# A change to a kernel

A Trainium2 kernel in Tile for eight cores. Each change is traced through the code before it is run; then its result is given, and at the end why.

## The inputs

From the reference program:

~~~python
kernel_name = 'mk_seq_postln_d1_jaxref_r4_859797'
~~~

The reference program's inputs, by name, type and shape, before any split over the cores:

~~~text
L0_attn_x: bfloat16 [2, 1024, 512]
L0_attn_Wq: bfloat16 [512, 512]
L0_attn_bq: bfloat16 [512]
L0_attn_Wk: bfloat16 [128, 512]
L0_attn_bk: bfloat16 [128]
L0_attn_Wv: bfloat16 [128, 512]
L0_attn_bv: bfloat16 [128]
L0_attn_Wo: bfloat16 [512, 512]
L0_attn_bo: bfloat16 [512]
L0_ffn_gate_w: bfloat16 [1408, 512]
L0_ffn_up_w: bfloat16 [1408, 512]
L0_ffn_down_w: bfloat16 [512, 1408]
L0_ffn_gate_s: bfloat16 [1408]
L0_ffn_up_s: bfloat16 [1408]
L0_ffn_down_s: bfloat16 [512]
~~~

## The kernel

This version passes the check below.

~~~python
from collections import deque
import numpy as np
import concourse.bass as bass
import concourse.tile as tile
from concourse import mybir
F32 = mybir.dt.float32
BF = mybir.dt.bfloat16
FH = mybir.dt.float16
U32 = mybir.dt.uint32
I32 = mybir.dt.int32
AF = mybir.ActivationFunctionType
OP = mybir.AluOpType
AX = mybir.AxisListType
P = 128
D = 512
INTER = 1408
NI = INTER // P
SEQ = 1024
QW = 0.4
def input_shard_spec():
    return {"L0_attn_x": ("core_a", None, None)}
def _tables():
    inv = 1.0 / 10000.0 ** (np.arange(0, 16, 2, dtype=np.float32) / np.float32(16))
    ang = np.arange(SEQ, dtype=np.float32)[:, None] * inv[None, :].astype(np.float32)
    c = np.concatenate([np.cos(ang), np.cos(ang)], -1)
    s = np.concatenate([-np.sin(ang), np.sin(ang)], -1)
    cs = np.stack([c, s], 1).astype(np.float32)
    rots = []
    for r in range(4):
        t = np.roll(cs, -256 * r, axis=0).reshape(8, P, 2, 16).transpose(1, 0, 2, 3)
        rots.append(t.reshape(P, 256))
    return np.ascontiguousarray(np.stack(rots))
def kernel(tc, ins, outs):
    nc = tc.nc
    x = ins["L0_attn_x"]
    out = outs[0]
    rope_d = nc.inline_tensor(_tables(), name="rope_tab")
    id_d = nc.inline_tensor(np.eye(P, dtype=np.float16), name="ident_tab")
    pid = nc.sync.partition_id()
    blk = pid % 4
    from contextlib import ExitStack
    with ExitStack() as es, nc.allow_low_precision(reason="bf16 and fp16 operands"), nc.allow_non_contiguous_dma(reason="broadcast rows"):
        con = es.enter_context(tc.sbuf_pool(name="con", bufs=1))
        wk = es.enter_context(tc.sbuf_pool(name="wk", bufs=2))
        pp = es.enter_context(tc.sbuf_pool(name="pp", bufs=4))
        ps_s = es.enter_context(tc.psum_pool(name="ps_s", bufs=1))
        ps_o = es.enter_context(tc.psum_pool(name="ps_o", bufs=1))
        ps_m = es.enter_context(tc.psum_pool(name="ps_m", bufs=3))
        wkvT = con.tile([P, 4, 256], BF, name="wkvT")
        wqT = con.tile([P, 4, D], BF, name="wqT")
        woT = con.tile([P, 4, D], BF, name="woT")
        gT = con.tile([P, 4, INTER], BF, name="gT")
        uT = con.tile([P, 4, INTER], BF, name="uT")
        dT = con.tile([P, NI, D], BF, name="dT")
        xT = [con.tile([P, 4, 256], BF, name=f"xT{j}") for j in range(4)]
        xown = con.tile([P, 2, D], BF, name="xown")
        cs = con.tile([P, 8, 2, 16], F32, name="cs")
        idh = con.tile([P, P], FH, name="idh")
        idb = con.tile([P, P], BF, name="idb")
        brow = con.tile([1, 768], BF, name="brow")
        borow = con.tile([1, D], BF, name="borow")
        ones = con.tile([1, P], BF, name="ones")
        warm = con.tile([P, 512], BF, name="warm")
        gs_b = con.tile([P, INTER], BF, name="gs_b")
        us_b = con.tile([P, INTER], BF, name="us_b")
        ds_b = con.tile([P, D], BF, name="ds_b")
        dsh = con.tile([P, D], BF, name="dsh")
        Kn = [con.tile([P, 2, 2, 4, 32], FH, name=f"Kn{u}") for u in range(4)]
        Vn = [con.tile([P, 2, 8, 32], BF, name=f"Vn{u}") for u in range(4)]
        Qn = [con.tile([P, 2, 4, 4, 32], FH, name=f"Qn{t}") for t in range(2)]
        Qt = [con.tile([P, 2, 4, 32], FH, name=f"Qt{t}") for t in range(2)]
        KT = [con.tile([P, 2, 256], FH, name=f"KT{u}") for u in range(4)]
        QT = [[con.tile([P, 4, P], FH, name=f"QT{t}{g}") for g in range(2)] for t in range(2)]
        SUM = con.tile([P, 2, 2, 16], F32, name="SUM")
        onat = [con.tile([P, D], BF, name=f"onat{t}") for t in range(2)]
        n2 = [con.tile([P, 32], F32, name=f"n2_{t}") for t in range(2)]
        top = [con.tile([P, 1], F32, name=f"top_{t}") for t in range(2)]
        oh = [con.tile([P, 32], F32, name=f"oh_{t}") for t in range(2)]
        noh = [con.tile([P, 32], F32, name=f"noh_{t}") for t in range(2)]
        otop = [con.tile([P, D], BF, name=f"otop{t}") for t in range(2)]
        res = [con.tile([P, D], BF, name=f"res{t}") for t in range(2)]
        ms = es.enter_context(tc.manual_schedule())
        nc.scalar.dma_start_transpose(wqT[:], ins["L0_attn_Wq"][:, :])
        nc.scalar.dma_start_transpose(wkvT[:, :, 0:128], ins["L0_attn_Wk"][:, :])
        nc.scalar.dma_start_transpose(wkvT[:, :, 128:256], ins["L0_attn_Wv"][:, :])
        for j in range(4):
            rows = ((blk + j) % 4) * 256
            nc.sync.dma_start_transpose(xT[j][:], x[0, bass.ds(rows, 256), :])
            if j == 0:
                nc.sync.dma_start(cs[:].rearrange("p a b c -> p (a b c)"), rope_d[bass.ds(blk, 1), :, :].rearrange("a p f -> p (a f)"))
        nc.gpsimd.dma_start(brow[0:1, 0:512], ins["L0_attn_bq"][:].unsqueeze(0))
        nc.gpsimd.dma_start(brow[0:1, 512:640], ins["L0_attn_bk"][:].unsqueeze(0))
        nc.gpsimd.dma_start(brow[0:1, 640:768], ins["L0_attn_bv"][:].unsqueeze(0))
        nc.gpsimd.dma_start(idh[:], id_d[:, :])
        nc.gpsimd.dma_start(borow[0:1, :], ins["L0_attn_bo"][:].unsqueeze(0))
        nc.sync.dma_start(xown[:], x[0, bass.ds(blk * 256, 256), :].rearrange("(t p) d -> p t d", p=P))
        nc.sync.dma_start_transpose(gT[:], ins["L0_ffn_gate_w"][:, :])
        nc.sync.dma_start(gs_b[:], ins["L0_ffn_gate_s"][:].unsqueeze(0).to_broadcast([P, INTER]))
        nc.sync.dma_start_transpose(uT[:], ins["L0_ffn_up_w"][:, :])
        nc.sync.dma_start(us_b[:], ins["L0_ffn_up_s"][:].unsqueeze(0).to_broadcast([P, INTER]))
        nc.sync.dma_start_transpose(dT[:], ins["L0_ffn_down_w"][:, :])
        nc.sync.dma_start(ds_b[:], ins["L0_ffn_down_s"][:].unsqueeze(0).to_broadcast([P, D]))
        nc.sync.dma_start_transpose(woT[:], ins["L0_attn_Wo"][:, :])
        nc.vector.memset(warm[:], 1.0)
        nc.vector.memset(ones[:], 1.0)
        nc.vector.memset(Kn[0][:], 0.0)
        nc.vector.memset(Kn[0][:, :, :, :, 16:17], 1.0)
        nc.vector.memset(Qn[0][:], 0.0)
        nc.gpsimd.memset(Vn[0][:], 1.0)
        for u in range(1, 4):
            nc.gpsimd.memset(Kn[u][:], 0.0)
            nc.gpsimd.memset(Kn[u][:, :, :, :, 16:17], 1.0)
            nc.gpsimd.memset(Vn[u][:], 1.0)
        nc.gpsimd.memset(Qt[0][:], 0.0)
        nc.gpsimd.memset(Qn[1][:], 0.0)
        nc.gpsimd.memset(Qt[1][:], 0.0)
        junk = wk.tile([P, 1], BF, name="junk")
        nc.scalar.activation(junk[:], warm[:, 0:1], AF.Exp)
        def kv_mm(u, ps):
            for i in range(2):
                for kt in range(4):
                    nc.tensor.matmul(ps[:, i, :], lhsT=xT[u][:, kt, i * P : (i + 1) * P], rhs=wkvT[:, kt, :], start=(kt == 0), stop=False)
                nc.tensor.matmul(ps[:, i, :], lhsT=ones[0:1, :], rhs=brow[0:1, 512:768], start=False, stop=True)
        def v_copy(u, ps, eng):
            eng(Vn[u][:, :, :, 0:16], ps[:, :, 128:256].rearrange("p t (h d) -> p t h d", d=16))
        def k_rope(u, ps):
            kin = ps[:, :, 0:128].rearrange("p t (h d) -> p t h d", d=16)
            ct = cs[:, 2 * u : 2 * u + 2]
            t1 = wk.tile([P, 2, 8, 16], FH, name="t1")
            t2 = wk.tile([P, 2, 8, 16], FH, name="t2")
            nc.vector.tensor_tensor(t2[:, :, :, 0:8], kin[:, :, :, 8:16], ct[:, :, 1, 0:8].unsqueeze(2).to_broadcast([P, 2, 8, 8]), OP.mult)
            nc.vector.tensor_tensor(t2[:, :, :, 8:16], kin[:, :, :, 0:8], ct[:, :, 1, 8:16].unsqueeze(2).to_broadcast([P, 2, 8, 8]), OP.mult)
            nc.vector.tensor_tensor(t1[:], kin, ct[:, :, 0].unsqueeze(2).to_broadcast([P, 2, 8, 16]), OP.mult)
            kout = Kn[u][:].rearrange("p t g j d -> p t (g j) d")[:, :, :, 0:16]
            nc.vector.tensor_tensor(kout, t1[:], t2[:], OP.add)
        def k_tr(u, pt):
            for gg in range(2):
                for i in range(2):
                    nc.tensor.transpose(pt[:, gg, i, :], Kn[u][:, i, gg].rearrange("p j d -> p (j d)"), idh[:])
        def k_copy(u, pt, eng):
            eng(KT[u][:].rearrange("p g (t k) -> p g t k", k=P), pt)
        def q_mm(t, ps):
            for kt in range(4):
                nc.tensor.matmul(ps, lhsT=xT[0][:, kt, t * P : (t + 1) * P], rhs=wqT[:, kt, :], start=(kt == 0), stop=False)
            nc.tensor.matmul(ps, lhsT=ones[0:1, :], rhs=brow[0:1, 0:512], start=False, stop=True)
        def q_rope(t, ps):
            qin = ps.rearrange("p (h d) -> p h d", d=16)
            t1 = wk.tile([P, 32, 16], FH, name="tq1")
            t2 = wk.tile([P, 32, 16], FH, name="tq2")
            nc.vector.tensor_tensor(t1[:], qin, cs[:, t, 0].unsqueeze(1).to_broadcast([P, 32, 16]), OP.mult)
            nc.vector.tensor_tensor(t2[:, :, 0:8], qin[:, :, 8:16], cs[:, t, 1, 0:8].unsqueeze(1).to_broadcast([P, 32, 8]), OP.mult)
            nc.vector.tensor_tensor(t2[:, :, 8:16], qin[:, :, 0:8], cs[:, t, 1, 8:16].unsqueeze(1).to_broadcast([P, 32, 8]), OP.mult)
            for gg in range(2):
                a = t1[:, gg * 16 : (gg + 1) * 16].rearrange("p (j r) d -> p j r d", r=4)
                b = t2[:, gg * 16 : (gg + 1) * 16].rearrange("p (j r) d -> p j r d", r=4)
                o = Qn[t][:, gg].rearrange("p r j d -> p j r d")[:, :, :, 0:16]
                nc.vector.tensor_tensor(o, a, b, OP.add)
        def qheads(t):
            return Qn[t][:].rearrange("p g r j d -> p (g r j) d")
        def std(v):
            return v.rearrange("p (g j r) -> p g r j", g=2, r=4)
        def q_norm(t, sq):
            nc.vector.tensor_reduce(n2[t][:].rearrange("p (g r j) -> p g j r", g=2, r=4), sq[:].rearrange("p (g j r) d -> p g j r d", g=2, r=4), AX.X, OP.add)
            nc.vector.tensor_reduce(top[t][:], n2[t][:], AX.X, OP.max)
        def q_shift(t):
            ohm = wk.tile([P, 32], F32, name="ohm")
            nc.vector.tensor_scalar(ohm[:], n2[t][:], top[t][:], -30000.0, OP.is_ge, OP.mult)
            b = wk.tile([P, 32], F32, name="sb")
            nc.vector.scalar_tensor_tensor(b[:], n2[t][:], -QW, ohm[:], OP.mult, OP.add)
            nc.vector.tensor_scalar(qheads(t)[:, :, 16:17], b[:].unsqueeze(2), -60000.0, None, OP.max)
        def q_tr(t, gg, pt):
            for r in range(4):
                nc.tensor.transpose(pt[:, r, :], Qn[t][:, gg, r].rearrange("p j d -> p (j d)"), idh[:])
        def q_copy(t, gg, pt, eng):
            eng(QT[t][gg][:], pt)
        def scores(m, h):
            t, gg, c = m // 16, (m // 8) % 2, m % 8
            s = ps_s.tile([P, 2, 512], F32, tag="sa" if h == 0 else "sb", name="pss")
            for i in range(2):
                j = 2 * h + i
                nc.tensor.matmul(
                    s[:, i, :],
                    lhsT=KT[c // 2][32 * j : 32 * j + 32, gg, (c % 2) * P : (c % 2 + 1) * P],
                    rhs=QT[t][gg][32 * j : 32 * j + 32].rearrange("p r q -> p (r q)"),
                    start=True, stop=True,
                )
            e = pp.tile([P, 2, 512], BF, tag="e", name="e")
            nc.scalar.activation(e[:], s[:], AF.Exp, scale=0.25)
            return e
        otile = {}
        obs = {}
        done_top = [False, False]
        def pv(m, ea, eb):
            gg, c = (m // 8) % 2, m % 8
            if c == 0:
                otile[m // 8] = ps_o.tile([P, 512], F32, tag="o", name="pso")
            o = otile[m // 8]
            for j in range(4):
                e = ea if j < 2 else eb
                nc.tensor.matmul(
                    o[32 * j : 32 * j + 32, :],
                    lhsT=Vn[c // 2][:, c % 2, gg * 4 + j, :],
                    rhs=e[:, j % 2, :],
                    start=(c == 0), stop=(c == 7), tile_position=(0, 32 * j), skip_group_check=True,
                )
        def gen_kv(u, ps):
            k_rope(u, ps)
            v_copy(u, ps, nc.vector.tensor_copy)
            yield 1
            pt = ps_m.tile([P, 2, 2, P], FH, tag="m", name="pskt")
            k_tr(u, pt)
            k_copy(u, pt[:], nc.vector.tensor_copy)
            yield 0
        def gen_q1():
            ps = ps_m.tile([P, D], F32, tag="m", name="psq")
            q_mm(1, ps[:])
            q_rope(1, ps[:])
            q = qheads(1)[:, :, 0:16]
            sq = wk.tile([P, 32, 16], F32, name="sq1")
            nc.vector.tensor_tensor(sq[:], q, q, OP.mult)
            nc.vector.tensor_reduce(n2[1][:], sq[:], AX.X, OP.add)
            nc.vector.tensor_reduce(top[1][:], n2[1][:], AX.X, OP.max)
            q_shift(1)
            yield 6
            for gg in range(2):
                pt = ps_m.tile([P, 4, P], FH, tag="m", name="psqt")
                q_tr(1, gg, pt)
                q_copy(1, gg, pt[:], nc.vector.tensor_copy)
                yield 1
        def gen_top(t):
            nc.vector.tensor_scalar(oh[t][:], n2[t][:], top[t][:], None, OP.is_ge)
            nc.vector.tensor_scalar(noh[t][:], oh[t][:], -1.0, 1.0, OP.mult, OP.add)
            q = qheads(t)[:, :, 0:16]
            qm = wk.tile([P, 2, 4, 4, 16], FH, name="qm")
            nc.vector.tensor_tensor(qm[:].rearrange("p g r j d -> p (g r j) d"), q, oh[t][:].unsqueeze(2).to_broadcast([P, 32, 16]), OP.mult)
            for gg in range(2):
                nc.vector.tensor_reduce(Qt[t][:, gg, :, 0:16], qm[:, gg].rearrange("p r j d -> p j d r"), AX.X, OP.add)
            yield 3
            pt = ps_m.tile([P, 2, P], FH, tag="m", name="pstop")
            for gg in range(2):
                nc.tensor.transpose(pt[:, gg, :], Qt[t][:, gg].rearrange("p j d -> p (j d)"), idh[:])
            qtt = wk.tile([P, 2, P], FH, name="qtt")
            nc.vector.tensor_copy(qtt[:], pt[:])
            yield 1
            ps = [ps_m.tile([P, 512], F32, tag="m", name=f"pstops{h}") for h in range(2)]
            mx = wk.tile([P, 2], F32, name="mx")
            for h in range(2):
                for i in range(2):
                    for gg in range(2):
                        nc.tensor.matmul(ps[h][:, i * 256 : (i + 1) * 256], lhsT=qtt[:, gg, :], rhs=KT[2 * h + i][:, gg, :], start=(gg == 0), stop=(gg == 1))
                nc.vector.tensor_reduce(mx[:, h : h + 1], ps[h][:], AX.X, OP.max)
                yield 0
            nm = wk.tile([P, 1], F32, name="nm")
            nc.vector.tensor_scalar(nm[:], mx[:, 0:1], mx[:, 1:2], -0.25, OP.max, OP.mult)
            yield 2
            et = wk.tile([P, 2, 512], BF, name="et")
            for h in range(2):
                nc.scalar.activation(et[:, h, :], ps[h][:], AF.Exp, bias=nm[:], scale=0.25)
            yield 2
            pt = ps_m.tile([P, 8, P], BF, tag="m", name="pset")
            for c in range(8):
                nc.tensor.transpose(pt[:, c, :], et[:, c // 4, (c % 4) * P : (c % 4 + 1) * P], idb[:])
            eT = wk.tile([P, 8, P], BF, name="eT")
            nc.vector.tensor_copy(eT[:], pt[:])
            yield 1
            po = ps_m.tile([P, 8, 32], F32, tag="m", name="psot")
            for c in range(8):
                nc.tensor.matmul(po[:].rearrange("p h d -> p (h d)"), lhsT=eT[:, c, :], rhs=Vn[c // 2][:, c % 2].rearrange("p h d -> p (h d)"), start=(c == 0), stop=(c == 7))
            rt = wk.tile([P, 8], F32, name="rt")
            nc.vector.reciprocal(rt[:], po[:, :, 16])
            ot = wk.tile([P, 8, 16], BF, name="ot")
            nc.vector.tensor_tensor(ot[:], po[:, :, 0:16], rt[:].unsqueeze(2).to_broadcast([P, 8, 16]), OP.mult)
            for gg in range(2):
                a = ot[:, gg * 4 : gg * 4 + 4].unsqueeze(2).to_broadcast([P, 4, 4, 16])
                w = oh[t][:, gg * 16 : gg * 16 + 16].rearrange("p (r j) -> p j r", r=4).unsqueeze(3).to_broadcast([P, 4, 4, 16])
                nc.vector.tensor_tensor(otop[t][:, gg * 256 : (gg + 1) * 256].rearrange("p (j r d) -> p j r d", r=4, d=16), a, w, OP.mult)
            done_top[t] = True
            yield 0
        def gen_fin(t, gg):
            ob = obs[t * 2 + gg]
            yield 1
            while not done_top[t]:
                yield None
            pt = ps_m.tile([P, 4, 4, 32], BF, tag="m", name="psob")
            for r in range(4):
                nc.tensor.transpose(pt[:, r].rearrange("p j d -> p (j d)"), ob[:, r * P : (r + 1) * P], idb[:])
            nc.vector.tensor_copy(SUM[:, t, gg, :].rearrange("p (r j) -> p r j", r=4), pt[:, :, :, 16])
            rec = wk.tile([P, 16], F32, name="rec")
            nc.vector.tensor_scalar(rec[:], SUM[:, t, gg, :], 1e-35, None, OP.max)
            nc.vector.reciprocal(rec[:], rec[:])
            rc2 = wk.tile([P, 16], F32, name="rc2")
            nc.vector.tensor_tensor(rc2[:], rec[:], noh[t][:, gg * 16 : gg * 16 + 16], OP.mult)
            ov_ = onat[t][:, gg * 256 : (gg + 1) * 256]
            nc.vector.tensor_tensor(
                ov_.rearrange("p (j r d) -> p r j d", r=4, d=16), pt[:, :, :, 0:16],
                rc2[:].rearrange("p (r j) -> p r j", r=4).unsqueeze(3).to_broadcast([P, 4, 4, 16]), OP.mult)
            nc.vector.tensor_tensor(ov_, ov_, otop[t][:, gg * 256 : (gg + 1) * 256], OP.add)
            yield 0
        def rsqrt(v):
            b = wk.tile([P, 1], U32, name="rs_b")
            nc.vector.tensor_scalar(b[:], v.bitcast(U32), 1, None, OP.logical_shift_right)
            y = wk.tile([P, 1], F32, name="rs_y")
            nc.vector.tensor_scalar(y[:].bitcast(I32), b[:].bitcast(I32), -1.0, float(0x5F3759DF), OP.mult, OP.add)
            for _ in range(3):
                a = wk.tile([P, 1], F32, name="rs_a")
                nc.vector.tensor_scalar(a[:], y[:], y[:], v, OP.mult, OP.mult)
                nc.vector.tensor_scalar(a[:], a[:], -0.5, 1.5, OP.mult, OP.add)
                y2 = wk.tile([P, 1], F32, name="rs_y")
                nc.vector.tensor_scalar(y2[:], y[:], a[:], None, OP.mult)
                y = y2
            return y
        def lnorm(dst, z):
            st = wk.tile([P, 6], F32, name="st")
            nc.vector.bn_stats(st[:], z)
            mv = wk.tile([P, 2], F32, name="mv")
            nc.vector.bn_aggr(mv[:], st[:])
            v = wk.tile([P, 1], F32, name="v")
            nc.vector.tensor_scalar(v[:], mv[:, 1:2], 1e-5, None, OP.add)
            y = rsqrt(v[:])
            nc.vector.tensor_scalar(dst, z, mv[:, 0:1], y[:], OP.subtract, OP.mult)
        def trans4(dst, src):
            pt = ps_m.tile([P, 4, P], BF, tag="m", name="pst4")
            for kt in range(4):
                nc.tensor.transpose(pt[:, kt, :], src[:, kt * P : (kt + 1) * P], idb[:])
            nc.vector.tensor_copy(dst, pt[:])
        def gen_post(t):
            oT = wk.tile([P, 4, P], BF, name="oT")
            trans4(oT[:], onat[t])
            yield 1
            ps = ps_m.tile([P, D], F32, tag="m", name="psy")
            nc.tensor.matmul(ps[:], lhsT=ones[0:1, :], rhs=borow[0:1, :], start=True, stop=False)
            for kt in range(4):
                nc.tensor.matmul(ps[:], lhsT=oT[:, kt, :], rhs=woT[:, kt, :], start=False, stop=(kt == 3))
                if kt == 1:
                    yield 0
            z = wk.tile([P, D], F32, name="z")
            nc.vector.tensor_tensor(z[:], ps[:], xown[:, t, :], OP.add)
            x1 = wk.tile([P, D], BF, name="x1")
            lnorm(x1[:], z[:])
            yield 6
            x1T = wk.tile([P, 4, P], BF, name="x1T")
            trans4(x1T[:], x1)
            yield 1
            hT = wk.tile([P, NI, P], BF, name="hT")
            pend = None
            for i0 in range(0, NI, 4):
                n = min(4, NI - i0)
                pg = ps_m.tile([P, 4, P], F32, tag="m", name="psg")
                pu = ps_m.tile([P, 4, P], F32, tag="m", name="psu")
                for (pw, w) in ((pg, gT), (pu, uT)):
                    for i in range(n):
                        for kt in range(4):
                            nc.tensor.matmul(pw[:, i, :], lhsT=w[:, kt, (i0 + i) * P : (i0 + i + 1) * P], rhs=x1T[:, kt, :], start=(kt == 0), stop=(kt == 3))
                        if i % 2 == 1 or i == n - 1:
                            if pw is pu and i == 1:
                                th = wk.tile([P, 4, P], F32, name="th")
                                nc.scalar.activation(th[:, 0:n], pg[:, 0:n], AF.Tanh, scale=0.5)
                                sg = wk.tile([P, 4, P], F32, name="sg")
                                nc.vector.scalar_tensor_tensor(sg[:, 0:n], th[:, 0:n], 1.0, pg[:, 0:n], OP.add, OP.mult)
                            if pw is pu and i == n - 1:
                                nc.vector.tensor_tensor(hT[:, i0 : i0 + n, :], sg[:, 0:n], pu[:, 0:n], OP.mult)
                            yield 0
            pf = ps_m.tile([P, D], F32, tag="m", name="psf")
            for i in range(NI):
                nc.tensor.matmul(pf[:], lhsT=hT[:, i, :], rhs=dT[:, i, :], start=(i == 0), stop=(i == NI - 1))
                if i % 2 == 1:
                    yield 0
            z2 = wk.tile([P, D], F32, name="z")
            nc.vector.tensor_tensor(z2[:], pf[:], x1[:], OP.add)
            lnorm(res[t][:], z2[:])
            yield 0
        def folds():
            for kt in range(4):
                nc.gpsimd.tensor_tensor(gT[:, kt, :], gT[:, kt, :], gs_b[:], OP.mult)
            for kt in range(4):
                nc.gpsimd.tensor_tensor(uT[:, kt, :], uT[:, kt, :], us_b[:], OP.mult)
            nc.gpsimd.tensor_scalar(dsh[:], ds_b[:], 0.5, None, OP.mult)
            for i in range(NI):
                nc.gpsimd.tensor_tensor(dT[:, i, :], dT[:, i, :], dsh[:], OP.mult)
        tb = ps_s.tile([P, 2, 1024], FH, tag="sb", name="pro_b")
        for _ in range(9):
            wt = ps_o.tile([P, 512], F32, tag="o", name="pswarm")
            nc.tensor.matmul(wt[:], lhsT=warm[:, 0:128], rhs=warm[:], start=True, stop=True)
        ta = ps_s.tile([P, 2, 512], F32, tag="sa", name="pro_a")
        psq = ta[:, 0, :]
        pk0 = ta[:, 1, :].rearrange("p (t f) -> p t f", t=2)
        q_mm(0, psq)
        kv_mm(0, pk0)
        pks = {}
        for u in range(1, 4):
            pks[u] = ps_m.tile([P, 2, 256], F32, tag="m", name=f"pskv{u}")
            kv_mm(u, pks[u])
        sq0 = wk.tile([P, 32, 16], F32, name="sq0")
        nc.scalar.activation(sq0[:].rearrange("p h d -> p (h d)"), psq, AF.Square)
        q_rope(0, psq)
        q_norm(0, sq0)
        nc.vector.tensor_copy(idb[:], idh[:])
        k_rope(0, pk0)
        q_shift(0)
        v_copy(0, pk0, nc.scalar.copy)
        ptk = tb[:, 0, 0:512].rearrange("p (g t k) -> p g t k", g=2, t=2)
        ptq = tb[:, 1, 0:512].rearrange("p (r q) -> p r q", r=4)
        k_tr(0, ptk)
        k_copy(0, ptk, nc.scalar.copy)
        q_tr(0, 0, ptq)
        q_copy(0, 0, ptq, nc.vector.tensor_copy)
        ptq1 = ps_o.tile([P, 4, P], FH, tag="o", name="pro_q1")
        q_tr(0, 1, ptq1)
        folds()
        lanes = []
        def slot():
            for l in lanes:
                if l[1] > 0:
                    l[1] -= 1
            for l in lanes:
                if l[1] == 0:
                    n = next(l[0], "end")
                    if n is None:
                        continue
                    if n == "end":
                        lanes.remove(l)
                    else:
                        l[1] = n
                    return
        def chain(*gs):
            for g in gs:
                yield from g
        lanes.append([chain(gen_kv(1, pks[1]), gen_kv(2, pks[2]), gen_kv(3, pks[3]), gen_top(0), gen_q1(), gen_top(1)), 0])
        prev = None
        ea = scores(0, 0)
        eb = scores(0, 1)
        q_copy(0, 1, ptq1[:], nc.vector.tensor_copy)
        for m in range(32):
            slot()
            if m + 1 < 32:
                na = scores(m + 1, 0)
                slot()
                nb = scores(m + 1, 1)
            pv(m, ea, eb)
            if m + 1 < 32:
                ea, eb = na, nb
            if m % 8 == 7:
                t, gg = m // 16, (m // 8) % 2
                ob = wk.tile([P, 512], BF, name="ob")
                nc.vector.tensor_copy(ob[:], otile[m // 8][:])
                obs[m // 8] = ob
                if gg == 0:
                    lanes.append([gen_fin(t, gg), 0])
                else:
                    lanes.append([chain(gen_fin(t, gg), gen_post(t)), 0])
        while lanes:
            slot()
        gath = con.tile([P, 8, 2 * D], BF, name="gath")
        mine = con.tile([P, 2 * D], BF, name="mine")
        for t in range(2):
            nc.vector.tensor_copy(mine[:, t * D : (t + 1) * D], res[t][:])
        from concourse.kernels.custom_comms.mesh import tile_mesh_allgather_device
        tile_mesh_allgather_device(tc, gath[:], mine[:], "R p f -> S p R f", replica_groups=[list(range(8))])
        ov = out.rearrange("b (c t p) d -> p (b c) t d", t=2, p=P)
        for r in range(8):
            nc.sync.dma_start(ov[:, r], gath[:, r, :].rearrange("p (t d) -> p t d", t=2))
~~~

## The check

Each version is built for the chip and then run in the instruction-level simulator with its race detector on. The run must end, and the outputs must be finite and agree with the reference within bounds. A version can fail by a data race, a semaphore race, a deadlock, NaN or inf, wrong values, a read of memory that it has not written, or a refusal by the build. The simulator fills memory that was never written with NaN and refuses most reads of bytes that still belong to an earlier tile. Tile gives a tile its slot at its first write; tiles of one tag take their slots in the order in which the code first writes them, while other ready work may be reordered; a deadlock over slots is found when the kernel is built. The race detector takes semaphore waits and drains, with what follows from them, as order. Queue order serves between TensorE's matmuls and transposes, except in the row-tile case below; on another engine it does not order a compute instruction's write after an earlier compute instruction's read, whatever the distance. It also counts as data races, when nothing orders them, two engines on one PSUM bank and 32-partition quadrant, reads included; two matmuls from different row tiles of one tiling mode into one bank and quadrant; and two Pool instructions in which different Q7 cores both read or both write the same 16 partitions, the cores being counted from each operand's start partition. A wait on an engine's compute instruction covers its earlier compute instructions. Most reads of SBUF or PSUM bytes last written under another tensor's name are refused, padding included.

## Change 1, to the kernel above

~~~diff
--- before.py
+++ after.py
@@ -25,24 +25,19 @@
     c = np.concatenate([np.cos(ang), np.cos(ang)], -1)
     s = np.concatenate([-np.sin(ang), np.sin(ang)], -1)
     cs = np.stack([c, s], 1).astype(np.float32)
-    rots = []
-    for r in range(4):
-        t = np.roll(cs, -256 * r, axis=0).reshape(8, P, 2, 16).transpose(1, 0, 2, 3)
-        rots.append(t.reshape(P, 256))
-    return np.ascontiguousarray(np.stack(rots))
+    return np.ascontiguousarray(cs.reshape(8, P, 32).transpose(1, 0, 2))
 def kernel(tc, ins, outs):
     nc = tc.nc
     x = ins["L0_attn_x"]
     out = outs[0]
     rope_d = nc.inline_tensor(_tables(), name="rope_tab")
     id_d = nc.inline_tensor(np.eye(P, dtype=np.float16), name="ident_tab")
-    pid = nc.sync.partition_id()
-    blk = pid % 4
+    blk = nc.scalar.partition_id() % 4
     from contextlib import ExitStack
     with ExitStack() as es, nc.allow_low_precision(reason="bf16 and fp16 operands"), nc.allow_non_contiguous_dma(reason="broadcast rows"):
         con = es.enter_context(tc.sbuf_pool(name="con", bufs=1))
         wk = es.enter_context(tc.sbuf_pool(name="wk", bufs=2))
-        pp = es.enter_context(tc.sbuf_pool(name="pp", bufs=4))
+        pp = es.enter_context(tc.sbuf_pool(name="pp", bufs=8))
         ps_s = es.enter_context(tc.psum_pool(name="ps_s", bufs=1))
         ps_o = es.enter_context(tc.psum_pool(name="ps_o", bufs=1))
         ps_m = es.enter_context(tc.psum_pool(name="ps_m", bufs=3))
@@ -52,13 +47,17 @@
         gT = con.tile([P, 4, INTER], BF, name="gT")
         uT = con.tile([P, 4, INTER], BF, name="uT")
         dT = con.tile([P, NI, D], BF, name="dT")
-        xT = [con.tile([P, 4, 256], BF, name=f"xT{j}") for j in range(4)]
-        xown = con.tile([P, 2, D], BF, name="xown")
+        xT = [con.tile([P, 4, 512], BF, name=f"xT{j}") for j in range(2)]
+        xoT = [con.tile([P, 4, P], BF, name=f"xoT{t}") for t in range(2)]
+        xown = [con.tile([P, D], BF, name=f"xown{t}") for t in range(2)]
+        xob = [con.tile([P, D], BF, name=f"xob{t}") for t in range(2)]
+        csq = con.tile([P, 2, 2, 16], F32, name="csq")
         cs = con.tile([P, 8, 2, 16], F32, name="cs")
         idh = con.tile([P, P], FH, name="idh")
         idb = con.tile([P, P], BF, name="idb")
         brow = con.tile([1, 768], BF, name="brow")
-        borow = con.tile([1, D], BF, name="borow")
+        bo_b = con.tile([P, D], BF, name="bo_b")
+        zero = con.tile([P, P], BF, name="zero")
         ones = con.tile([1, P], BF, name="ones")
         warm = con.tile([P, 512], BF, name="warm")
         gs_b = con.tile([P, INTER], BF, name="gs_b")
@@ -80,29 +79,31 @@
         otop = [con.tile([P, D], BF, name=f"otop{t}") for t in range(2)]
         res = [con.tile([P, D], BF, name=f"res{t}") for t in range(2)]
         ms = es.enter_context(tc.manual_schedule())
-        nc.scalar.dma_start_transpose(wqT[:], ins["L0_attn_Wq"][:, :])
-        nc.scalar.dma_start_transpose(wkvT[:, :, 0:128], ins["L0_attn_Wk"][:, :])
-        nc.scalar.dma_start_transpose(wkvT[:, :, 128:256], ins["L0_attn_Wv"][:, :])
-        for j in range(4):
-            rows = ((blk + j) % 4) * 256
-            nc.sync.dma_start_transpose(xT[j][:], x[0, bass.ds(rows, 256), :])
-            if j == 0:
-                nc.sync.dma_start(cs[:].rearrange("p a b c -> p (a b c)"), rope_d[bass.ds(blk, 1), :, :].rearrange("a p f -> p (a f)"))
+        xr = x[0].rearrange("(n p) d -> n p d", p=P)
+        nc.sync.dma_start_transpose(wqT[:], ins["L0_attn_Wq"][:, :])
+        nc.gpsimd.dma_start(idh[:], id_d[:, :])
+        nc.scalar.dma_start(xown[0][:], xr[bass.ds(blk * 2, 1), :, :].rearrange("a p d -> p (a d)"))
+        nc.sync.dma_start_transpose(wkvT[:, :, 0:128], ins["L0_attn_Wk"][:, :])
+        nc.scalar.dma_start(csq[:].rearrange("p t c d -> p (t c d)"), rope_d[:, bass.ds(blk * 2, 2), :].rearrange("p t f -> p (t f)"))
+        nc.sync.dma_start_transpose(xT[0][:], x[0, 0:512, :])
+        nc.scalar.dma_start(cs[:].rearrange("p a b c -> p (a b c)"), rope_d.rearrange("p t f -> p (t f)"))
+        nc.sync.dma_start_transpose(wkvT[:, :, 128:256], ins["L0_attn_Wv"][:, :])
+        nc.sync.dma_start_transpose(xT[1][:], x[0, 512:1024, :])
+        nc.scalar.dma_start(xown[1][:], xr[bass.ds(blk * 2 + 1, 1), :, :].rearrange("a p d -> p (a d)"))
         nc.gpsimd.dma_start(brow[0:1, 0:512], ins["L0_attn_bq"][:].unsqueeze(0))
         nc.gpsimd.dma_start(brow[0:1, 512:640], ins["L0_attn_bk"][:].unsqueeze(0))
         nc.gpsimd.dma_start(brow[0:1, 640:768], ins["L0_attn_bv"][:].unsqueeze(0))
-        nc.gpsimd.dma_start(idh[:], id_d[:, :])
-        nc.gpsimd.dma_start(borow[0:1, :], ins["L0_attn_bo"][:].unsqueeze(0))
-        nc.sync.dma_start(xown[:], x[0, bass.ds(blk * 256, 256), :].rearrange("(t p) d -> p t d", p=P))
         nc.sync.dma_start_transpose(gT[:], ins["L0_ffn_gate_w"][:, :])
         nc.sync.dma_start(gs_b[:], ins["L0_ffn_gate_s"][:].unsqueeze(0).to_broadcast([P, INTER]))
         nc.sync.dma_start_transpose(uT[:], ins["L0_ffn_up_w"][:, :])
         nc.sync.dma_start(us_b[:], ins["L0_ffn_up_s"][:].unsqueeze(0).to_broadcast([P, INTER]))
         nc.sync.dma_start_transpose(dT[:], ins["L0_ffn_down_w"][:, :])
         nc.sync.dma_start(ds_b[:], ins["L0_ffn_down_s"][:].unsqueeze(0).to_broadcast([P, D]))
+        nc.sync.dma_start(bo_b[:], ins["L0_attn_bo"][:].unsqueeze(0).to_broadcast([P, D]))
         nc.sync.dma_start_transpose(woT[:], ins["L0_attn_Wo"][:, :])
         nc.vector.memset(warm[:], 1.0)
         nc.vector.memset(ones[:], 1.0)
+        nc.vector.memset(zero[:], 0.0)
         nc.vector.memset(Kn[0][:], 0.0)
         nc.vector.memset(Kn[0][:, :, :, :, 16:17], 1.0)
         nc.vector.memset(Qn[0][:], 0.0)
@@ -119,7 +120,7 @@
         def kv_mm(u, ps):
             for i in range(2):
                 for kt in range(4):
-                    nc.tensor.matmul(ps[:, i, :], lhsT=xT[u][:, kt, i * P : (i + 1) * P], rhs=wkvT[:, kt, :], start=(kt == 0), stop=False)
+                    nc.tensor.matmul(ps[:, i, :], lhsT=xT[u // 2][:, kt, ((u % 2) * 2 + i) * P : ((u % 2) * 2 + i + 1) * P], rhs=wkvT[:, kt, :], start=(kt == 0), stop=False)
                 nc.tensor.matmul(ps[:, i, :], lhsT=ones[0:1, :], rhs=brow[0:1, 512:768], start=False, stop=True)
         def v_copy(u, ps, eng):
             eng(Vn[u][:, :, :, 0:16], ps[:, :, 128:256].rearrange("p t (h d) -> p t h d", d=16))
@@ -139,17 +140,22 @@
                     nc.tensor.transpose(pt[:, gg, i, :], Kn[u][:, i, gg].rearrange("p j d -> p (j d)"), idh[:])
         def k_copy(u, pt, eng):
             eng(KT[u][:].rearrange("p g (t k) -> p g t k", k=P), pt)
-        def q_mm(t, ps):
+        def x_tr(t, pt):
             for kt in range(4):
-                nc.tensor.matmul(ps, lhsT=xT[0][:, kt, t * P : (t + 1) * P], rhs=wqT[:, kt, :], start=(kt == 0), stop=False)
-            nc.tensor.matmul(ps, lhsT=ones[0:1, :], rhs=brow[0:1, 0:512], start=False, stop=True)
+                nc.tensor.transpose(pt[:, kt, :], xown[t][:, kt * P : (kt + 1) * P], idb[:])
+            nc.vector.tensor_copy(xoT[t][:], pt)
+        def q_mm(t, ps, ks=(0, 1, 2, 3)):
+            for kt in ks:
+                nc.tensor.matmul(ps, lhsT=xoT[t][:, kt, :], rhs=wqT[:, kt, :], start=(kt == 0), stop=False)
+            if 3 in ks:
+                nc.tensor.matmul(ps, lhsT=ones[0:1, :], rhs=brow[0:1, 0:512], start=False, stop=True)
         def q_rope(t, ps):
             qin = ps.rearrange("p (h d) -> p h d", d=16)
             t1 = wk.tile([P, 32, 16], FH, name="tq1")
             t2 = wk.tile([P, 32, 16], FH, name="tq2")
-            nc.vector.tensor_tensor(t1[:], qin, cs[:, t, 0].unsqueeze(1).to_broadcast([P, 32, 16]), OP.mult)
-            nc.vector.tensor_tensor(t2[:, :, 0:8], qin[:, :, 8:16], cs[:, t, 1, 0:8].unsqueeze(1).to_broadcast([P, 32, 8]), OP.mult)
-            nc.vector.tensor_tensor(t2[:, :, 8:16], qin[:, :, 0:8], cs[:, t, 1, 8:16].unsqueeze(1).to_broadcast([P, 32, 8]), OP.mult)
+            nc.vector.tensor_tensor(t1[:], qin, csq[:, t, 0].unsqueeze(1).to_broadcast([P, 32, 16]), OP.mult)
+            nc.vector.tensor_tensor(t2[:, :, 0:8], qin[:, :, 8:16], csq[:, t, 1, 0:8].unsqueeze(1).to_broadcast([P, 32, 8]), OP.mult)
+            nc.vector.tensor_tensor(t2[:, :, 8:16], qin[:, :, 0:8], csq[:, t, 1, 8:16].unsqueeze(1).to_broadcast([P, 32, 8]), OP.mult)
             for gg in range(2):
                 a = t1[:, gg * 16 : (gg + 1) * 16].rearrange("p (j r) d -> p j r d", r=4)
                 b = t2[:, gg * 16 : (gg + 1) * 16].rearrange("p (j r) d -> p j r d", r=4)
@@ -157,10 +163,8 @@
                 nc.vector.tensor_tensor(o, a, b, OP.add)
         def qheads(t):
             return Qn[t][:].rearrange("p g r j d -> p (g r j) d")
-        def std(v):
-            return v.rearrange("p (g j r) -> p g r j", g=2, r=4)
         def q_norm(t, sq):
-            nc.vector.tensor_reduce(n2[t][:].rearrange("p (g r j) -> p g j r", g=2, r=4), sq[:].rearrange("p (g j r) d -> p g j r d", g=2, r=4), AX.X, OP.add)
+            nc.vector.tensor_reduce(n2[t][:], sq[:], AX.X, OP.add)
             nc.vector.tensor_reduce(top[t][:], n2[t][:], AX.X, OP.max)
         def q_shift(t):
             ohm = wk.tile([P, 32], F32, name="ohm")
@@ -189,7 +193,7 @@
             return e
         otile = {}
         obs = {}
-        done_top = [False, False]
+        ready = [False, False]
         def pv(m, ea, eb):
             gg, c = (m // 8) % 2, m % 8
             if c == 0:
@@ -211,51 +215,72 @@
             k_tr(u, pt)
             k_copy(u, pt[:], nc.vector.tensor_copy)
             yield 0
-        def gen_q1():
-            ps = ps_m.tile([P, D], F32, tag="m", name="psq")
-            q_mm(1, ps[:])
-            q_rope(1, ps[:])
-            q = qheads(1)[:, :, 0:16]
-            sq = wk.tile([P, 32, 16], F32, name="sq1")
-            nc.vector.tensor_tensor(sq[:], q, q, OP.mult)
-            nc.vector.tensor_reduce(n2[1][:], sq[:], AX.X, OP.add)
-            nc.vector.tensor_reduce(top[1][:], n2[1][:], AX.X, OP.max)
-            q_shift(1)
-            yield 6
-            for gg in range(2):
-                pt = ps_m.tile([P, 4, P], FH, tag="m", name="psqt")
-                q_tr(1, gg, pt)
-                q_copy(1, gg, pt[:], nc.vector.tensor_copy)
-                yield 1
-        def gen_top(t):
+        def gen_topscore(t, out):
             nc.vector.tensor_scalar(oh[t][:], n2[t][:], top[t][:], None, OP.is_ge)
-            nc.vector.tensor_scalar(noh[t][:], oh[t][:], -1.0, 1.0, OP.mult, OP.add)
             q = qheads(t)[:, :, 0:16]
             qm = wk.tile([P, 2, 4, 4, 16], FH, name="qm")
             nc.vector.tensor_tensor(qm[:].rearrange("p g r j d -> p (g r j) d"), q, oh[t][:].unsqueeze(2).to_broadcast([P, 32, 16]), OP.mult)
             for gg in range(2):
                 nc.vector.tensor_reduce(Qt[t][:, gg, :, 0:16], qm[:, gg].rearrange("p r j d -> p j d r"), AX.X, OP.add)
-            yield 3
+            yield 4
             pt = ps_m.tile([P, 2, P], FH, tag="m", name="pstop")
             for gg in range(2):
                 nc.tensor.transpose(pt[:, gg, :], Qt[t][:, gg].rearrange("p j d -> p (j d)"), idh[:])
             qtt = wk.tile([P, 2, P], FH, name="qtt")
             nc.vector.tensor_copy(qtt[:], pt[:])
             yield 1
-            ps = [ps_m.tile([P, 512], F32, tag="m", name=f"pstops{h}") for h in range(2)]
             mx = wk.tile([P, 2], F32, name="mx")
             for h in range(2):
+                ps = ps_m.tile([P, 512], F32, tag="m", name=f"pstops{h}")
+                out.append(ps)
                 for i in range(2):
                     for gg in range(2):
-                        nc.tensor.matmul(ps[h][:, i * 256 : (i + 1) * 256], lhsT=qtt[:, gg, :], rhs=KT[2 * h + i][:, gg, :], start=(gg == 0), stop=(gg == 1))
-                nc.vector.tensor_reduce(mx[:, h : h + 1], ps[h][:], AX.X, OP.max)
+                        nc.tensor.matmul(ps[:, i * 256 : (i + 1) * 256], lhsT=qtt[:, gg, :], rhs=KT[2 * h + i][:, gg, :], start=(gg == 0), stop=(gg == 1))
+                nc.vector.tensor_reduce(mx[:, h : h + 1], ps[:], AX.X, OP.max)
                 yield 0
+            out.append(mx)
+        def gen_q1():
+            pt = ps_m.tile([P, 4, P], BF, tag="m", name="psx1")
+            x_tr(1, pt[:])
+            yield 1
+            ps = ps_m.tile([P, D], F32, tag="m", name="psq")
+            q_mm(1, ps[:], (0, 1))
+            yield 0
+            q_mm(1, ps[:], (2, 3))
+            q_rope(1, ps[:])
+            q = qheads(1)[:, :, 0:16]
+            sq = wk.tile([P, 32, 16], BF, name="sq1")
+            nc.vector.tensor_tensor(sq[:], q, q, OP.mult)
+            q_norm(1, sq)
+            out = []
+            yield from gen_topscore(1, out)
+            mx = out[2]
+            mt = wk.tile([P, 1], F32, name="mt")
+            nc.vector.tensor_tensor(mt[:], mx[:, 0:1], mx[:, 1:2], OP.max)
+            a = wk.tile([P, 32], F32, name="sa")
+            nc.vector.tensor_scalar(a[:], n2[1][:], QW, None, OP.mult)
+            b = wk.tile([P, 32], F32, name="sb")
+            nc.vector.scalar_tensor_tensor(b[:], a[:], mt[:], oh[1][:], OP.subtract, OP.mult)
+            nc.vector.tensor_tensor(qheads(1)[:, :, 16:17], b[:].unsqueeze(2), a[:].unsqueeze(2), OP.subtract)
+            yield 2
+            for gg in range(2):
+                pt = ps_m.tile([P, 4, P], FH, tag="m", name="psqt")
+                q_tr(1, gg, pt)
+                q_copy(1, gg, pt[:], nc.vector.tensor_copy)
+                yield 0
+            ready[1] = True
+        def gen_top0():
+            t = 0
+            nc.vector.tensor_scalar(noh[t][:], n2[t][:], top[t][:], None, OP.is_lt)
+            out = []
+            yield from gen_topscore(t, out)
+            mx = out[2]
             nm = wk.tile([P, 1], F32, name="nm")
             nc.vector.tensor_scalar(nm[:], mx[:, 0:1], mx[:, 1:2], -0.25, OP.max, OP.mult)
-            yield 2
+            yield 1
             et = wk.tile([P, 2, 512], BF, name="et")
             for h in range(2):
-                nc.scalar.activation(et[:, h, :], ps[h][:], AF.Exp, bias=nm[:], scale=0.25)
+                nc.scalar.activation(et[:, h, :], out[h][:], AF.Exp, bias=nm[:], scale=0.25)
             yield 2
             pt = ps_m.tile([P, 8, P], BF, tag="m", name="pset")
             for c in range(8):
@@ -263,9 +288,11 @@
             eT = wk.tile([P, 8, P], BF, name="eT")
             nc.vector.tensor_copy(eT[:], pt[:])
             yield 1
-            po = ps_m.tile([P, 8, 32], F32, tag="m", name="psot")
+            po = ps_m.tile([P, 8, 17], F32, tag="m", name="psot")
             for c in range(8):
-                nc.tensor.matmul(po[:].rearrange("p h d -> p (h d)"), lhsT=eT[:, c, :], rhs=Vn[c // 2][:, c % 2].rearrange("p h d -> p (h d)"), start=(c == 0), stop=(c == 7))
+                nc.tensor.matmul(po[:], lhsT=eT[:, c, :], rhs=Vn[c // 2][:, c % 2, :, 0:17], start=(c == 0), stop=(c == 7))
+                if c == 3:
+                    yield 0
             rt = wk.tile([P, 8], F32, name="rt")
             nc.vector.reciprocal(rt[:], po[:, :, 16])
             ot = wk.tile([P, 8, 16], BF, name="ot")
@@ -274,12 +301,12 @@
                 a = ot[:, gg * 4 : gg * 4 + 4].unsqueeze(2).to_broadcast([P, 4, 4, 16])
                 w = oh[t][:, gg * 16 : gg * 16 + 16].rearrange("p (r j) -> p j r", r=4).unsqueeze(3).to_broadcast([P, 4, 4, 16])
                 nc.vector.tensor_tensor(otop[t][:, gg * 256 : (gg + 1) * 256].rearrange("p (j r d) -> p j r d", r=4, d=16), a, w, OP.mult)
-            done_top[t] = True
+            ready[0] = True
             yield 0
         def gen_fin(t, gg):
             ob = obs[t * 2 + gg]
             yield 1
-            while not done_top[t]:
+            while t == 0 and not ready[0]:
                 yield None
             pt = ps_m.tile([P, 4, 4, 32], BF, tag="m", name="psob")
             for r in range(4):
@@ -288,20 +315,21 @@
             rec = wk.tile([P, 16], F32, name="rec")
             nc.vector.tensor_scalar(rec[:], SUM[:, t, gg, :], 1e-35, None, OP.max)
             nc.vector.reciprocal(rec[:], rec[:])
-            rc2 = wk.tile([P, 16], F32, name="rc2")
-            nc.vector.tensor_tensor(rc2[:], rec[:], noh[t][:, gg * 16 : gg * 16 + 16], OP.mult)
+            if t == 0:
+                nc.vector.tensor_tensor(rec[:], rec[:], noh[t][:, gg * 16 : gg * 16 + 16], OP.mult)
             ov_ = onat[t][:, gg * 256 : (gg + 1) * 256]
             nc.vector.tensor_tensor(
                 ov_.rearrange("p (j r d) -> p r j d", r=4, d=16), pt[:, :, :, 0:16],
-                rc2[:].rearrange("p (r j) -> p r j", r=4).unsqueeze(3).to_broadcast([P, 4, 4, 16]), OP.mult)
-            nc.vector.tensor_tensor(ov_, ov_, otop[t][:, gg * 256 : (gg + 1) * 256], OP.add)
+                rec[:].rearrange("p (r j) -> p r j", r=4).unsqueeze(3).to_broadcast([P, 4, 4, 16]), OP.mult)
+            if t == 0:
+                nc.vector.tensor_tensor(ov_, ov_, otop[t][:, gg * 256 : (gg + 1) * 256], OP.add)
             yield 0
         def rsqrt(v):
             b = wk.tile([P, 1], U32, name="rs_b")
             nc.vector.tensor_scalar(b[:], v.bitcast(U32), 1, None, OP.logical_shift_right)
             y = wk.tile([P, 1], F32, name="rs_y")
             nc.vector.tensor_scalar(y[:].bitcast(I32), b[:].bitcast(I32), -1.0, float(0x5F3759DF), OP.mult, OP.add)
-            for _ in range(3):
+            for _ in range(2):
                 a = wk.tile([P, 1], F32, name="rs_a")
                 nc.vector.tensor_scalar(a[:], y[:], y[:], v, OP.mult, OP.mult)
                 nc.vector.tensor_scalar(a[:], a[:], -0.5, 1.5, OP.mult, OP.add)
@@ -328,13 +356,12 @@
             trans4(oT[:], onat[t])
             yield 1
             ps = ps_m.tile([P, D], F32, tag="m", name="psy")
-            nc.tensor.matmul(ps[:], lhsT=ones[0:1, :], rhs=borow[0:1, :], start=True, stop=False)
             for kt in range(4):
-                nc.tensor.matmul(ps[:], lhsT=oT[:, kt, :], rhs=woT[:, kt, :], start=False, stop=(kt == 3))
+                nc.tensor.matmul(ps[:], lhsT=oT[:, kt, :], rhs=woT[:, kt, :], start=(kt == 0), stop=(kt == 3))
                 if kt == 1:
                     yield 0
             z = wk.tile([P, D], F32, name="z")
-            nc.vector.tensor_tensor(z[:], ps[:], xown[:, t, :], OP.add)
+            nc.vector.tensor_tensor(z[:], ps[:], xob[t][:], OP.add)
             x1 = wk.tile([P, D], BF, name="x1")
             lnorm(x1[:], z[:])
             yield 6
@@ -342,7 +369,7 @@
             trans4(x1T[:], x1)
             yield 1
             hT = wk.tile([P, NI, P], BF, name="hT")
-            pend = None
+            cnt = 0
             for i0 in range(0, NI, 4):
                 n = min(4, NI - i0)
                 pg = ps_m.tile([P, 4, P], F32, tag="m", name="psg")
@@ -351,15 +378,18 @@
                     for i in range(n):
                         for kt in range(4):
                             nc.tensor.matmul(pw[:, i, :], lhsT=w[:, kt, (i0 + i) * P : (i0 + i + 1) * P], rhs=x1T[:, kt, :], start=(kt == 0), stop=(kt == 3))
-                        if i % 2 == 1 or i == n - 1:
-                            if pw is pu and i == 1:
+                        if True:
+                            if pw is pu and i == 0:
                                 th = wk.tile([P, 4, P], F32, name="th")
                                 nc.scalar.activation(th[:, 0:n], pg[:, 0:n], AF.Tanh, scale=0.5)
                                 sg = wk.tile([P, 4, P], F32, name="sg")
                                 nc.vector.scalar_tensor_tensor(sg[:, 0:n], th[:, 0:n], 1.0, pg[:, 0:n], OP.add, OP.mult)
                             if pw is pu and i == n - 1:
                                 nc.vector.tensor_tensor(hT[:, i0 : i0 + n, :], sg[:, 0:n], pu[:, 0:n], OP.mult)
-                            yield 0
+                            cnt += 4
+                            if cnt >= 8:
+                                cnt = 0
+                                yield 0
             pf = ps_m.tile([P, D], F32, tag="m", name="psf")
             for i in range(NI):
                 nc.tensor.matmul(pf[:], lhsT=hT[:, i, :], rhs=dT[:, i, :], start=(i == 0), stop=(i == NI - 1))
@@ -370,6 +400,8 @@
             lnorm(res[t][:], z2[:])
             yield 0
         def folds():
+            for t in range(2):
+                nc.gpsimd.tensor_tensor(xob[t][:], xown[t][:], bo_b[:], OP.add)
             for kt in range(4):
                 nc.gpsimd.tensor_tensor(gT[:, kt, :], gT[:, kt, :], gs_b[:], OP.mult)
             for kt in range(4):
@@ -377,28 +409,28 @@
             nc.gpsimd.tensor_scalar(dsh[:], ds_b[:], 0.5, None, OP.mult)
             for i in range(NI):
                 nc.gpsimd.tensor_tensor(dT[:, i, :], dT[:, i, :], dsh[:], OP.mult)
+        nc.vector.tensor_copy(idb[:], idh[:])
         tb = ps_s.tile([P, 2, 1024], FH, tag="sb", name="pro_b")
-        for _ in range(9):
-            wt = ps_o.tile([P, 512], F32, tag="o", name="pswarm")
+        wt = ps_o.tile([P, 512], F32, tag="o", name="pswarm")
+        for _ in range(10):
             nc.tensor.matmul(wt[:], lhsT=warm[:, 0:128], rhs=warm[:], start=True, stop=True)
         ta = ps_s.tile([P, 2, 512], F32, tag="sa", name="pro_a")
         psq = ta[:, 0, :]
         pk0 = ta[:, 1, :].rearrange("p (t f) -> p t f", t=2)
+        pks = {u: ps_m.tile([P, 2, 256], F32, tag="m", name=f"pskv{u}") for u in range(1, 4)}
+        x_tr(0, tb[:, 0, 0:512].bitcast(BF).rearrange("p (k q) -> p k q", k=4))
         q_mm(0, psq)
         kv_mm(0, pk0)
-        pks = {}
         for u in range(1, 4):
-            pks[u] = ps_m.tile([P, 2, 256], F32, tag="m", name=f"pskv{u}")
             kv_mm(u, pks[u])
-        sq0 = wk.tile([P, 32, 16], F32, name="sq0")
-        nc.scalar.activation(sq0[:].rearrange("p h d -> p (h d)"), psq, AF.Square)
         q_rope(0, psq)
+        sq0 = wk.tile([P, 32, 16], BF, name="sq0")
+        nc.scalar.activation(sq0[:], qheads(0)[:, :, 0:16], AF.Square)
+        k_rope(0, pk0)
         q_norm(0, sq0)
-        nc.vector.tensor_copy(idb[:], idh[:])
-        k_rope(0, pk0)
         q_shift(0)
         v_copy(0, pk0, nc.scalar.copy)
-        ptk = tb[:, 0, 0:512].rearrange("p (g t k) -> p g t k", g=2, t=2)
+        ptk = tb[:, 0, 512:1024].rearrange("p (g t k) -> p g t k", g=2, t=2)
         ptq = tb[:, 1, 0:512].rearrange("p (r q) -> p r q", r=4)
         k_tr(0, ptk)
         k_copy(0, ptk, nc.scalar.copy)
@@ -412,34 +444,45 @@
             for l in lanes:
                 if l[1] > 0:
                     l[1] -= 1
-            for l in lanes:
+            for l in list(lanes):
                 if l[1] == 0:
                     n = next(l[0], "end")
+                    if n == "end":
+                        lanes.remove(l)
+                        continue
                     if n is None:
                         continue
-                    if n == "end":
-                        lanes.remove(l)
-                    else:
-                        l[1] = n
-                    return
+                    l[1] = n
+                    return True
+            return False
+        def keep_warm(m):
+            o = otile.get(m // 8)
+            if o is not None and started.get(m // 8):
+                nc.tensor.matmul(o[:], lhsT=zero[:], rhs=warm[:], start=False, stop=False, skip_group_check=True)
         def chain(*gs):
             for g in gs:
                 yield from g
-        lanes.append([chain(gen_kv(1, pks[1]), gen_kv(2, pks[2]), gen_kv(3, pks[3]), gen_top(0), gen_q1(), gen_top(1)), 0])
-        prev = None
-        ea = scores(0, 0)
-        eb = scores(0, 1)
+        started = {}
+        lanes.append([chain(gen_kv(1, pks[1]), gen_kv(2, pks[2]), gen_kv(3, pks[3]), gen_top0(), gen_q1()), 0])
+        es_ = {}
+        es_[0] = (scores(0, 0), scores(0, 1))
         q_copy(0, 1, ptq1[:], nc.vector.tensor_copy)
         for m in range(32):
-            slot()
+            if not slot():
+                keep_warm(m)
             if m + 1 < 32:
                 na = scores(m + 1, 0)
-                slot()
-                nb = scores(m + 1, 1)
-            pv(m, ea, eb)
+            if m % 2 == 0:
+                if not slot():
+                    keep_warm(m)
             if m + 1 < 32:
-                ea, eb = na, nb
+                es_[m + 1] = (na, scores(m + 1, 1))
+            if m % 2 == 1:
+                for mm in (m - 1, m):
+                    pv(mm, *es_.pop(mm))
+                started[m // 8] = True
             if m % 8 == 7:
+                started[m // 8] = False
                 t, gg = m // 16, (m // 8) % 2
                 ob = wk.tile([P, 512], BF, name="ob")
                 nc.vector.tensor_copy(ob[:], otile[m // 8][:])
~~~

### Trace

1. Hunks in order.
   - `_tables` becomes one [128, 8, 32] table in absolute row order.
   - `blk` comes from `nc.scalar.partition_id()`. `pp` goes from 4 to 8 buffers.
   - `xT` becomes two [P,4,512] tiles. `xoT`, `xown[t]`, `xob[t]`, `csq`, `bo_b` and `zero` are new, and `borow` goes.
   - The DMA queue order changes, and all transposes move to sync.
   - `kv_mm` is reindexed, `x_tr` is new, `q_mm` takes a `ks` range, and `q_rope` reads `csq`. `q_norm` reduces directly.
   - `gen_topscore` is split out. `gen_q1` now holds transposition, projection, top scores and shift. `gen_top0` replaces `gen_top`, and `ready` replaces `done_top`.
   - `gen_fin` specialises on t, and `rsqrt` does two rounds. The output bias moves into `xob`, and the FFN yields are recounted.
   - The prologue is reordered, using tile `tb` for `x_tr`.
   - `slot` returns a bool and `keep_warm` is new. The main loop calls `slot` fewer times and issues `pv` in pairs.

2. Rope and rows. `cs.reshape(8, P, 32).transpose(1, 0, 2)` gives [p, block, 2·16]. `k_rope(u)` reads `cs[:, 2*u : 2*u + 2]`, which matches rows 256u onward. `kv_mm(u)` takes `xT[u // 2]` columns ((u%2)*2+i)*128: u=0 gives 0 and 128, u=1 gives 256 and 384, and u=3 gives 256 and 384 of the second tile. Those agree. `csq` takes blocks 2·blk and 2·blk+1, as do `xown[0]` and `xown[1]`. All three DMAs that use `blk` are on the scalar queue, whose register holds it. Key order changes, but softmax with no mask does not care.

3. Do transposes on one stream meet transposes on another? All of them are now issued from sync, and the scalar queue carries only plain copies. The Trainium skill names corruption only between different transposing streams, so that closes.

4. `x_tr(0, ...)` writes bank 0 of `tb` as BF16 through a bitcast, and `idb` is copied from `idh` before it. The copy to `xoT[0]` reads the same bytes. `ptk` later uses columns 512:1024 of the same bank, and `ptq` uses bank 1. The transposes do not accumulate, so clearing bits in the bank costs nothing. This closes.

5. Head order. `sq0` is taken from `qheads(0)`, so its index is g·16+r·4+j. `q_norm` writes `n2` in that order, and `oh` and the shift use it. `noh` as `is_lt` complements `is_ge`. For t=1 the shift is (a−mt)·oh − a, which is −mt on the top head and −a elsewhere. That is consistent with `gen_fin` dropping `noh` and `otop` at t=1.

6. `keep_warm`: `zero` is [P,128] and `warm` is 512 wide, so it adds zero to all 128 partitions of the `o` bank. It runs only where `started` is true, after a `pv` pair has set the bits. `started` is cleared at m%8==7. No value is changed.

7. `po` is now [P,8,17], which is 136 columns, fed by a matching strided rhs. Column 16 of `Vn` is 1.0 from the memset. That closes.

8. Slot timing. `slot` decrements a positive wait first and then runs the first lane at zero. A yield of 0 or 1 therefore resumes at the next slot, and a yield of k resumes k slots later. The main chain is first in `lanes`, so no other lane delays it. The loop calls `slot` once per m, and once more where `m % 2 == 0`. For m=2k the calls are numbered 3k+1 and 3k+2; for m=2k+1 the call is 3k+3.

9. The first trips.
   - `gen_kv(1)` runs at calls 1 and 2, `gen_kv(2)` at 3 and 4, and `gen_kv(3)` at 5 and 6.
   - `scores(2, 0)` is issued at m=1 after call 3, and KT[1] was written at call 2.
   - `scores(4, 0)` at m=3 follows call 6, and KT[2] is written at call 4.
   - `scores(6, 0)` at m=5 follows call 9, and KT[3] is written at call 6.
   - `Vn` is written earlier still. These hold.

10. The middle trips.
   - Call 7 starts `gen_top0` and reaches `yield 4`, so it resumes at 11 (`pstop`).
   - The two score halves are at 12 and 13.
   - `nm` is at 14, and `yield 1` leads to `et` at 15. `yield 2` then leads to `pset` at 17.
   - The first half of `po` is at 18, and the rest at 19 sets `ready[0]`.
   - `gen_q1` starts at 20 with `x_tr(1, ...)`. `q_mm(1, ps[:], (0, 1))` is at 21.
   - Call 22 finishes the projection and rope and goes into `gen_topscore(1, out)` up to `yield 4`.
   - Calls 26, 27 and 28 do `pstop` and the two halves.
   - Call 29 forms the shift, and `yield 2` leads to 31.
   - `q_copy(1, 0, ...)` is at call 31 and `q_copy(1, 1, ...)` at call 32.

11. When is QT[1][0] first read? `scores(m + 1, 0)` has t = 16 // 16 = 1 and gg = 0 at m=15. m=15 is 2·7+1, so only call 24 precedes it. Its `rhs=QT[t][gg][32 * j : 32 * j + 32]` is QT[1][0]. The only writer is `q_copy(1, 0, ...)` at call 31 = 3·10+1, which falls in m=20. Does anything hold the loop back? `ready[1] = True` is set after both copies, but no printed line reads `ready[1]`; `gen_fin` tests only `ready[0]`. The loop goes straight on to `scores(16, ...)`.

12. Cross-check with the old counts. Two slots per m gave 31 calls before `scores(16, 0)`, and the old `gen_q1` began at 19 and copied at 25 after `yield 6`. The old order had margin. The new one adds steps to `gen_q1` before the copy and cuts the calls to 24, so it is seven calls short.

13. Could reordering rescue it? Dependencies follow the order in which the code writes accesses, so a read traced before the first write has no producer. The later copy becomes a write after that read. `scores(16)` through `scores(20)`, the last issued at m=19 after call 30, all read QT[1][0] before any write. Nothing else, such as a memset, writes QT.

14. Is a slot deadlock met earlier? `ps_m` has three buffers. `pstops0` and `pstops1` are held from call 12 to 15, with no other allocation between, since `gen_fin(0, 0)` gives `None` until call 19. In the FFN, `pg` and `pu` hold two of the three. No cycle is found. `wk` tiles are consumed in order.

15. Forecast. The fault is certain on every schedule: the score matmuls for the second query tile read QT[1][0] before anything has written it. It should show as a read of never-written memory, ahead of any NaN it would carry to the output. How the builder itself treats a read with no earlier write is not shown in the printed lines, which leaves a small chance of a build refusal or of NaN being named instead.

Verdict before the run: it reads memory that it has not written, or goes out of bounds (chance of passing: 3 in 100).

### Result

The version read memory that it had not written, or went out of bounds.

~~~text
concourse.bass_interp.WorkerFailure: Worker process crashed during simulation: 1 (exit code 1), 2 (exit code 1), 3 (exit code 1), 4 (exit code 1), 5 (exit code 1), 6 (exit code 1), 7 (exit code 1), 8 (exit code 1)
Worker 1 raised RuntimeError: Attempt to read data for sbuf tensor QT10_159 (id: 51) accessed memory that's uninitialized
(The other workers' errors are in this exception's `raised`, and on stderr.)
~~~

## Trying a fix

Steps 10 and 11 found this fault. The message's QT10_159 is QT[1][0], read by scores(16, 0) after call 24 while its copy is call 31. A repair can drain slots until ready[1] before those scores, which also covers QT[1][1].

~~~diff
--- before.py
+++ after.py
@@ -472,4 +472,6 @@
                 keep_warm(m)
             if m + 1 < 32:
+                while m == 15 and not ready[1]:
+                    slot()
                 na = scores(m + 1, 0)
             if m % 2 == 0:
~~~

At m=15 the wait runs calls 25 to 33, so both QT copies of the second query tile are traced before scores(16, 0). Every call lowers a wait or advances a lane, so the loop ends. At most six of eight e tiles are live, and gen_fin(0, 0) takes one short ps_m tile. The remaining risk is a later fault in the shift without its clamp, keep_warm or the FFN lanes, which the crash hid. Chance of passing: 85 in 100.

The patched version passed the check.

The run confirms the cure in the simulator; the patched version was not run on a chip. The loop makes calls 25 to 33 before `scores(16, 0)`. `gen_fin(0, 0)` takes its `ps_m` tile at call 23, before that wait, not in it. The patch gives up spreading the rest of `gen_q1` over later trips. Testing `ready[1]` also awaits `QT[1][1]`, first read by `scores(24, 0)`. Giving `gen_q1` an earlier place in the chain would be another mend (not run).

## Why change 1 failed

The deciding rule is from the message and the check: a matmul's read of never-written SBUF bytes is refused. Before the change these lines were protected only by their counts: the read was just as unguarded, but 31 calls came before it and the copy fell at call 25. A chip would be harmed too: the code issues the matmuls before the copy, so they use whatever SBUF held (not run).

The trace in hindsight. Step 11 decided it, resting on the counts in steps 8 to 10. Recounted, these hold, as does step 12's seven-call shortfall. One reason in step 14 is false: `gen_fin(0, 0)` never gives `None`. Its lane is added after call 12, the main chain takes calls 13 to 15, it yields 1 at call 16, and its next turn is call 23, after `ready[0]` was set at 19. What keeps other allocations out of calls 12 to 15 is that the main chain runs at each of them, so the step's conclusion stands. The first result settles step 15's doubt: the build accepted a read with no earlier write, and the simulator then refused it. Step 14's finding of no slot deadlock agrees with a build that reached simulation. The patched version passed, so the crash hid no second fault that the check can find.

To carry over. When work on cooperative lanes is lengthened or the loop calls its scheduler less often, count the calls up to each tile's first write and up to its first read; a flag that is set but never tested protects nothing.
